# A change to a kernel

A Trainium2 kernel in raw Bass. Each change is traced through the code before it is run; then its result is given, and at the end why.

## The inputs

From the reference program:

~~~python
kernel_name = 'mk_gnn_resnorm_d2_gnn_r16_2f83c0'
~~~

The reference program's inputs, by name, type and shape:

~~~text
x: float32 [2500, 128]
src: int32 [82500]
dst: int32 [82500]
edge_attr_100: float32 [82500, 100]
edge_weight: float32 [82500]
L0_gnn_mlp_w1: float32 [6, 100, 128]
L0_gnn_mlp_b1: float32 [6, 128]
L0_gnn_mlp_w2: float32 [6, 128, 128]
L0_gnn_mlp_b2: float32 [6, 128]
L0_gnn_conv_w1: float32 [6, 128, 128]
L0_gnn_conv_w2: float32 [6, 128, 128]
L0_gnn_conv_b2: float32 [6, 128]
L0_gnn_lin_w: float32 [6, 128, 128]
L0_gnn_lin_b: float32 [6, 128]
L1_gnn_W1: float32 [3, 128, 128]
L1_gnn_b1: float32 [3, 128]
L1_gnn_W2: float32 [3, 128, 128]
L1_gnn_b2: float32 [3, 128]
L1_gnn_eps: float32 [3]
~~~

## The kernel

This version passes the check below. Parts that the changes do not touch are left out, as marked.

~~~python
import concourse.bass as bass
from concourse import mybir
from contextlib import ExitStack
import math
P = 128
N = 2500
E = 82500
F = 128
G = 100
L0 = 6
L1 = 3
TPG = 4
GE = TPG * P
S = 6
U = 18
Q = U // S
NG = -(-E // GE)
NIT = NG // U
assert NG % U == 0 and U % S == 0
EP = NG * GE
WIN = 32
KMAX = N // WIN + 1
CH = 512
NCH = -(-N // CH)
NP = NCH * CH
START_MAX = N
NCOL = N + WIN
NB = NP // P
# ... lines 29 to 34 stand in the diff
CUTOFF = 10.0
LN2 = math.log(2.0)
XCLAMP = 40.0
LN_EPS = 1e-5
EW_W1, EW_W2, EW_B1, EW_N = 0, F, 2 * F, 2 * F + 1
# ... lines 40 to 50 stand in the diff
        def psum(name, n):
            return [ctx.enter_context(nc.psum_tensor(f"{name}{i}", [P, 512], f32)) for i in range(n)]
        def sem(name):
            return ctx.enter_context(nc.semaphore(name))
        def slot_sems(name, n=S):
            return [sem(f"{name}{i}") for i in range(n)]
        hT = sb("hT", [P, NP])
        aggT = sb("aggT", [P, NP])
        ident = sb("ident", [P, P])
# ... lines 60 to 68 stand in the diff
        b2_rest = sb("b2_rest", [1, 2, F])
        b2_flat = sb("b2_flat", [1, 3, F], bf16)
        b2_parts = sb("b2_parts", [3, GE], bf16)
        node_w = sb("node_w", [P, NW_N])
        cb2_ln2 = sb("cb2_ln2", [P, 1])
# ... lines 74 to 77 left out
        base_f = sb("base_f", [P, NG])
        base_i = sb("base_i", [P, NG], i32)
        span_max = sb("span_max", [P, 1])
        span_i = sb("span_i", [P, 1], i32)
        span_s = sb("span_s", [P, 1], i32)
        passes = sb("passes", [P, 1], i32)
        counts = sb("counts", [P, NB + 1, NCOL], bf16)
        src_f = sb("src_f", [P, NG * TPG])
        scratch = counts[:, :, :].rearrange("p b n -> p (b n)").bitcast(f32)
# ... lines 87 to 92 stand in the diff
        ones_mat = sb("ones_mat", [P, P], bf16)
        rel_count = sb("rel_count", [P, BT])
# ... lines 95 to 98 left out
        attr = attr_buf[0:G]
        xT = attr_buf[:, 0:NCH, :].rearrange("p c n -> p (c n)")
        idx = sb("idx", [P, S, TPG], i32)
        rows = sb("rows", [P, S, GE])
        stage = rows[:, 0:NCH, :]
        rel_now = sb("rel_now", [P, U * TPG])
        cut_now = sb("cut_now", [P, U * TPG])
        win_now = sb("win_now", [P, WIN])
# ... lines 107 to 112 stand in the diff
        onehot = sb("onehot", [P, 2, HB * TPG, WIN])
        msg_flat = msg[:, :, :].rearrange("p b n -> p (b n)").bitcast(bf16)
        hi, mid, lo = parts = [src_hot[:, 0, :], src_hot[:, 1, :], msg_flat[:, 0:NP]]
        ps_h, ps_w, ps_a = (psum(name, 2) for name in ("ps_h", "ps_w", "ps_a"))
# ... lines 117 to 130 stand in the diff
                                                            ("mm2_", "msg_", "hot_", "agg_", "add_"))
        equal_done = slot_sems("equal_")
        exp_done = slot_sems("exp_")
        slices_set, win_set, count_slices = sem("slices_set"), sem("win_set"), sem("count_slices")
        tile_hot, tile_counted = slot_sems("tile_hot", TPG), slot_sems("tile_counted", TPG)
        count_added = sem("count_added")
        counts_ready = sem("counts_ready")
        hi_done, mid_done, lo_done, agg_sum, agg_in = (sem(s) for s in
            ("hi_done", "mid_done", "lo_done", "agg_sum", "agg_in"))
# ... lines 140 to 152 stand in the diff
        class Uses:
            def __init__(self, eng, n):
                self.eng, self.n, self.regs = eng, n, {}
            def value(self, u, scale=1, prime=1):
# ... lines 157 to 160 left out
            def wait(self, sems, u):
                self.eng.wait_ge(sems[u % S], self.value(u))
            def wait_count(self, sem, j):
                self.eng.wait_ge(sem, self.value(j * S))
            def wait_dma(self, sems, u, dmas=1):
                self.eng.wait_ge(sems[u % S], self.value(u, 16 * dmas, 0))
        def reached(c):
# ... lines 168 to 173 stand in the diff
        block = ctx.enter_context(nc.Block())
        @block.sync
        def _(sp):
# ... lines 177 to 184 stand in the diff
                    with sp.Fori(0, NIT) as it:
                        uses = Uses(sp, layer * (K * NIT) + k * NIT + it)
                        for u in range(U):
                            g = it * U + u
                            uses.wait(msg_done, u - S)
                            sp.dma_start(idx[:, u % S, :], src_d[bass.ds(g, 1)].rearrange("a p t -> (a p) t")
                                         ).then_inc(idx_in[u % S], 16)
                            if with_attr:
                                uses.wait(mm1_done, u - S)
# ... lines 194 to 215 stand in the diff
                sp.wait_ge(gin_w_free, g + 1)
                sp.dma_start(gin_w[:, :], gin_w_d[bass.ds(g, 1)].rearrange("a p t -> (a p) t")
                             ).then_inc(gin_w_in, 16)
                with sp.If(most > COUNT_MAX):
                    edge_loads(L0 + g, False)
# ... lines 221 to 239 stand in the diff
                        for u in range(U):
                            uses.wait_dma(idx_in, u)
                            uses.wait(msg_done, u - S)
# ... lines 243 to 257 stand in the diff
                pe.sem_inc(s, 1)
            def project(c, m, copied):
                pe.wait_ge(proj_copied, copied)
                for j in range(CH // P):
                    mm = pe.matmul(ps_t[c % 2][:, j * P:(j + 1) * P], hT[:, c * CH + j * P:c * CH + (j + 1) * P],
                                   m, start=True, stop=True)
                mm.then_inc(proj_done, 1)
# ... lines 265 to 269 left out
            K = load_passes(pe)
            def aggregate(uses, u, source):
                uses.wait(hot_done, u - u % HB)
                uses.wait(add_done, u - 2)
                for t in range(TPG):
                    mm = pe.matmul(ps_a[u % 2][:, 0:WIN], source[:, t * F:(t + 1) * F], onehot[:, u // HB % 2, u % HB * TPG + t, :],
                                   start=(t == 0), stop=(t == TPG - 1))
                mm.then_inc(agg_done[u % S], 1)
            def count_tile(uses, q):
# ... lines 279 to 282 left out
                for b in range(NB + 1):
                    src_side = src_hot[:, q % 2, b * P:(b + 1) * P] if b < NB else ones_mat[:, :]
                    mm = pe.matmul(ps_c[:, b * WIN:(b + 1) * WIN], src_side, dst_hot[:, j % 2, t, :],
# ... lines 286 to 295 stand in the diff
                                pe.wait_ge(b2_in, layer * (16 * TPG) + 16 * TPG)
                            if i < U:
                                uses.wait_dma(attr_in, i)
                                uses.wait(ssp_done, i - 2)
                                pe.matmul(ps_h[i % 2][:, :], edge_w[0:G, EW_W1:EW_W1 + F], attr[:, i % S, :],
                                          start=True, stop=True).then_inc(mm1_done[i % S], 1)
                            u = i - 2
                            if 0 <= u < U:
# ... lines 304 to 306 left out
                                for t in range(TPG):
                                    mm = pe.matmul(ps_w[u % 2][:, t * F:(t + 1) * F], hid[:, u % 3, t * P:(t + 1) * P],
                                                   edge_w[:, EW_W2:EW_W2 + F], start=False, stop=(t == TPG - 1))
                                mm.then_inc(mm2_done[u % S], 1)
                            u = i - 4
                            if u >= 0:
                                uses.wait(msg_done, u)
# ... lines 314 to 338 stand in the diff
                        pe.wait_ge(ln_sum, r * NCH + c + 1)
                        if c >= 2:
                            pe.wait_ge(ln_dev, r * NCH + c - 1)
                        pe.matmul(ps_h[c % 2][:, :], mean_mat[:, :], col(hT, c), start=True, stop=True
# ... lines 343 to 353 left out
            with pe.Fori(0, L1) as g:
# ... lines 355 to 365 left out
                with pe.Else():
                    for c in range(NCH):
                        for r, done in enumerate((hi_done, mid_done, lo_done)):
                            for b in range(NB):
# ... lines 370 to 376 left out
                                mm = pe.matmul(ps_t[c % 2][:, 0:reached(c)], parts[r][:, b * P:(b + 1) * P],
# ... lines 378 to 380 left out
                for c in range(NCH + 1):
# ... lines 382 to 387 left out
                    if c >= 1:
                        d = c - 1
                        pe.wait_ge(n_act, (g + L0) * NCH + d + 1)
                        if d >= 2:
                            pe.wait_ge(h_done, (g + L0) * NCH + d - 1)
                        pe.matmul(ps_w[d % 2][:, :], gin_w[:, GW_W2:GW_W2 + F], hid[:, d % 2, :],
                                  start=True, stop=True).then_inc(n_prod2, 1)
            layer_norm(1)
            for c in range(NCH):
                pe.wait_ge(ln_done, NCH + c + 1)
                project(c, ident[:, :], (L0 + L1 + 1) * NCH + c + 1)
# ... lines 399 to 442 stand in the diff
                        act.wait_ge(ln_dev, r * NCH + c + 1)
                        if c >= 2:
                            act.wait_ge(ln_var, r * NCH + c - 1)
                        act.activation(lg[:, c % 2, :], col(hT, c), ACT.Square).then_inc(ln_sq, 1)
                    if c >= 1:
# ... lines 448 to 451 left out
                        act.activation(ex[:, d % 2, :], ps_w[d % 2][:, :], ACT.Sqrt, bias=eps_col[:, :]
                                       ).then_inc(ln_std, 1)
            layer_norm(0)
            most = load_most_edges(act)
# ... lines 456 to 462 stand in the diff
                        if c < NCH:
                            act.wait_ge(proj_done, (g + (L0 + 1)) * NCH + c + 1)
                            act.copy(col(hi, c), ps_t[c % 2]).then_inc(hi_done, 1)
                        if c >= 1:
                            act.wait_ge(proj_copied, (g + (L0 + 1)) * NCH + c + 2)
                            act.copy(col(mid, c - 1), stage[:, c - 1, :]).then_inc(mid_done, 1)
                    act.wait_ge(agg_clear, g + (L0 + 1))
# ... lines 470 to 474 left out
                for c in range(NCH):
# ... lines 476 to 478 left out
                    act.activation(hid[:, c % 2, :], ps_h[c % 2][:, :], ACT.Relu,
                                   bias=gin_w[:, GW_B1:GW_B1 + 1]).then_inc(n_act, 1)
            layer_norm(1)
            for c in range(NCH):
                done = (L0 + L1 + 1) * NCH + c
# ... lines 484 to 487 left out
                act.dma_start(out_d[c * CH:c * CH + full * P, :].rearrange("(j p) f -> p j f", p=P),
                              stage[:, c, 0:full * F].rearrange("p (j f) -> p j f", f=F)).then_inc(out_done, 16)
# ... lines 490 to 493 left out
            act.wait_ge(out_done, 16 * (NCH + (1 if N % P else 0)))
        @block.vector
# ... lines 496 to 503 stand in the diff
            dve.wait_ge(pre, 1)
            grouped = dst_f[:, :].rearrange("p (g t) -> p g t", t=TPG)
            dve.tensor_reduce(base_f[:, :], grouped, AX.X, ALU.min)
# ... lines 507 to 512 stand in the diff
            dve.tensor_copy(src_f[:, :], src_i).then_inc(pre, 1)
            dve.wait_ge(ends_reduced, 1)
            dve.tensor_scalar(base_f[:, :], ends_all[:, 0, :], -1.0, None, ALU.mult).then_inc(pre, 1)
            dve.tensor_tensor(span, ends_all[:, 0, :], ends_all[:, 1, :], ALU.add).then_inc(pre, 1)
            dve.wait_ge(pre, 8)
            dve.tensor_reduce(span_max[:, :], span, AX.X, ALU.max).then_inc(pre, 1)
            dve.wait_ge(pre, 9)
            dve.tensor_copy(span_i[:, :], span_max[:, :]).then_inc(pre, 1)
            dve.wait_ge(pre, 10)
            dve.tensor_scalar(span_s[:, :], span_i[:, :], WIN.bit_length() - 1, None, ALU.arith_shift_right
                              ).then_inc(pre, 1)
            dve.wait_ge(pre, 11)
# ... lines 525 to 542 stand in the diff
                        t[:, first:first + tiles].unsqueeze(2).broadcast_to([P, tiles, WIN]))
            def match(u, signal):
                win, dst = windows_of(rel_now, u * TPG, HB * TPG)
                dve.tensor_tensor(onehot[:, u // HB % 2, :, :], win, dst, ALU.is_equal).then_inc(signal[u % S], 1)
# ... lines 547 to 566 left out
            def count_hot(uses, q):
                before = q - 2
                uses.wait_count(tile_counted[before % TPG], before // TPG)
                if q % TPG == 0:
                    win, dst = windows_of(rel_count, q, TPG)
# ... lines 572 to 574 left out
            def add_counts(uses, j, b):
# ... lines 576 to 579 left out
                dve.tensor_tensor(window, window, ps_c.rearrange("p (b w) -> p b w", w=WIN), ALU.add
                                  ).then_inc(count_added, 1)
            def iteration_slices(it, n):
# ... lines 583 to 589 stand in the diff
                    rest = b2_row[:, :] if r == 0 else b2_rest[:, r - 1, :]
                    dve.tensor_copy(b2_flat[:, r, :], rest).then_inc(b2_split, 1)
                    if r < 2:
# ... lines 593 to 600 stand in the diff
                        n = dve.snap(layer * (K * NIT) + k * NIT + it)
                        dve.wait_ge(win_set, (layer * K + k) * 2 + 2)
                        uses = Uses(dve, n)
# ... lines 604 to 609 stand in the diff
                                dve.tensor_scalar(xc[:, i % 2, :], ps_h[i % 2][:, :], edge_w[:, EW_B1:EW_B1 + 1],
                                                  XCLAMP, ALU.add, ALU.min).then_inc(clamp_done[i % S], 1)
                            u = i - 1
                            if 0 <= u < U:
                                uses.wait(log_done, u)
# ... lines 615 to 620 left out
                            if 0 <= u < U:
# ... lines 622 to 625 left out
                                dve.tensor_tensor(msg[:, u % 3, :], ps_w[u % 2][:, :], rows[:, u % S, :], ALU.mult
                                                  ).then_inc(msg_done[u % S], 1)
                                if u % HB == 0:
                                    weigh(uses, u)
                            if i in COUNT_STEP:
# ... lines 631 to 659 stand in the diff
                for c in range(NCH + 2):
                    if c < NCH:
# ... lines 662 to 664 left out
                    if c >= 2:
                        d = c - 2
                        dve.wait_ge(ln_std, r * NCH + d + 1)
                        dve.reciprocal(ex[:, d % 2, :], ex[:, d % 2, :]).then_inc(ln_inv, 1)
                        dve.wait_ge(ln_inv, r * NCH + d + 1)
                        dve.tensor_tensor(col(hT, d), col(hT, d), ex[:, d % 2, :], ALU.mult).then_inc(ln_done, 1)
                        if keep:
                            dve.wait_ge(ln_done, r * NCH + d + 1)
                            dve.tensor_copy(col(xT, d), col(hT, d)).then_inc(ln_keep, 1)
# ... lines 674 to 683 stand in the diff
            most = load_most_edges(dve)
            with dve.Fori(0, L1) as g:
                dve.wait_ge(gin_w_in, g * 16 + 16)
                dve.tensor_scalar(eps1[:, :], gin_w[:, GW_EPS:GW_EPS + 1], 1.0, None, ALU.add).then_inc(eps1_set, 1)
# ... lines 688 to 730 left out
def kernel(x, src, dst, edge_attr_100, edge_weight, L0_gnn_mlp_w1, L0_gnn_mlp_b1, L0_gnn_mlp_w2, L0_gnn_mlp_b2,
# ... lines 732 to 742 left out
    xT = np.ascontiguousarray(padded(arr(x), NP).T)
    src_g = np.ascontiguousarray(padded(arr(src), EP).reshape(NG, TPG, P).transpose(0, 2, 1))
    src_c = by_column(padded(arr(src), EP))
# ... lines 746 to 759 stand in the diff
    ident = np.eye(P, dtype=np.float32)
# ... lines 761 to 767 stand in the diff
        args.append(nc.dram_tensor(f"in_{name}", a.shape, mybir.dt.from_np(a.dtype), kind="ExternalInput").ap())
    out = nc.dram_tensor("out", (N, F), mybir.dt.float32, kind="ExternalOutput").ap()
    gnn_program(nc, *args, out)
    return run_bass_kernel_spmd(nc, [arrays], core_ids=[0]).results[0]["out"]
~~~

## The check

Each version is built for the chip and then run in the instruction-level simulator with its race detector on. The run must end, and the outputs must be finite and agree with the reference within bounds. A version can fail by a data race, a semaphore race, a deadlock, NaN or inf, wrong values, a read of memory that it has not written, or a refusal by the build. The simulator fills memory that was never written with NaN and refuses most reads of bytes that still belong to an earlier tile. The race detector takes semaphore waits and drains, with what follows from them, as order. Queue order serves between TensorE's matmuls and transposes, except in the row-tile case below; on another engine it does not order a compute instruction's write after an earlier compute instruction's read, whatever the distance. It also counts as data races, when nothing orders them, two engines on one PSUM bank and 32-partition quadrant, reads included; two matmuls from different row tiles of one tiling mode into one bank and quadrant; and two Pool instructions in which different Q7 cores both read or both write the same 16 partitions, the cores being counted from each operand's start partition. A wait on an engine's compute instruction covers its earlier compute instructions. Most reads of SBUF or PSUM bytes last written under another tensor's name are refused, padding included.

## Change 1, to the kernel above

~~~diff
--- before.py
+++ after.py
@@ -29,6 +29,8 @@
 HB = 2
 BG = NG // (L0 * NIT)
 BT = BG * TPG
+EARLY_AT = [(c + 1) * CH * NIT // N + 1 for c in range(NCH - 1)]
+assert len(set(EARLY_AT)) == NCH - 1 and EARLY_AT[-1] < NIT
 assert S % HB == 0 and U % HB == 0
 assert BG * L0 * NIT == NG and BG == Q
 COUNT_MAX = 255
@@ -40,11 +42,11 @@
 NW_CW2, NW_LIN, NW_NEXT, NW_CB2, NW_LB, NW_N = 0, F, 2 * F, 3 * F, 3 * F + 1, 3 * F + 2
 GW_W1, GW_W2, GW_B1, GW_B2, GW_EPS, GW_N = 0, F, 2 * F, 2 * F + 1, 2 * F + 2, 2 * F + 3
 COUNT_STEP = {1 + q + 2 * (q // TPG): q for q in range(BT)}
-def gnn_program(nc, xT_d, src_d, srcc_d, dst_d, ew_d, attr_d, edge_w_d, b2_d, first_w_d, node_w_d, gin_w_d, ident_d, iota_d, out_d):
+def gnn_program(nc, xT_d, src_d, srcc_d, dst_d, plan_d, ew_d, attr_d, edge_w_d, b2_d, first_w_d, node_w_d, gin_w_d, ident_d, iota_d, out_d):
     f32, i32, bf16, i16 = mybir.dt.float32, mybir.dt.int32, mybir.dt.bfloat16, mybir.dt.int16
     ACT, ALU, AX = mybir.ActivationFunctionType, mybir.AluOpType, mybir.AxisListType
     RMAX = bass.bass_isa.ReduceOp.max
-    table_d = nc.dram_tensor("node_table", [NP, F], f32, kind="Internal").ap()
+    table_d = [nc.dram_tensor(f"node_table{i}", [NP, F], f32, kind="Internal").ap() for i in range(2)]
     with ExitStack() as ctx:
         def sb(name, shape, dt=f32):
             return ctx.enter_context(nc.sbuf_tensor(name, shape, dt))
@@ -60,9 +62,13 @@
         mean_mat = sb("mean_mat", [P, P])
         ones3 = sb("ones3", [3, P], bf16)
         iota = sb("iota", [P, NP], i16)
-        half = sb("half", [P, 1])
+        half_col = sb("half_col", [P, 1])
         half_pi = sb("half_pi", [P, 1])
         eps_col = sb("eps_col", [P, 1])
+        plan = sb("plan", [P, NG + NIT])
+        early_now = sb("early_now", [P, NIT], i32)
+        slack = sb("slack", [P, 1])
+        sorted_dst = sb("sorted_dst", [P, 1])
         edge_w = sb("edge_w", [P, EW_N])
         b1_ln2 = sb("b1_ln2", [P, 1])
         b2_row = sb("b2_row", [1, F])
@@ -87,6 +93,10 @@
         dst_i, src_i, len_raw, len_mask = (scratch[:, i * NG * TPG:(i + 1) * NG * TPG] for i in range(4))
         dst_i, src_i = dst_i.bitcast(i32), src_i.bitcast(i32)
         ends, ends_all, span = (scratch[:, (4 * TPG + 2 * i) * NG:(4 * TPG + min(2 * i + 2, 5)) * NG] for i in range(3))
+        TABLES, ALL = (4 * TPG + 5) * NG, (NB + 1) * NCOL // 2
+        CLEAR_ACT = TABLES + 2 * NP
+        CLEAR_DVE = CLEAR_ACT + 5000
+        CLEAR_POOL = CLEAR_DVE + 4800
         ends, ends_all = (t.rearrange("p (a g) -> p a g", a=2) for t in (ends, ends_all))
         src_hot = sb("src_hot", [P, 2, NP], bf16)
         dst_hot = sb("dst_hot", [P, 2, TPG, WIN], bf16)
@@ -107,6 +117,7 @@
         xc = sb("xc", [P, 2, GE])
         first_w = xc[:, 1, 0:F]
         ex = sb("ex", [P, 2, GE])
+        stage_one = ex[:, 0, :]
         lg = sb("lg", [P, 2, GE])
         hid = sb("hid", [P, 3, GE])
         msg = sb("msg", [P, 3, GE])
@@ -117,14 +128,17 @@
         ps_pair = ctx.enter_context(nc.psum_tensor("ps_pair", [P, 1024], f32))
         ps_t = [ps_pair[:, 0:512], ps_pair[:, 512:1024]]
         ps_c = ps_pair[:, 0:(NB + 1) * WIN]
-        dst_in, first_in, consts_in, consts_set = sem("dst_in"), sem("first_in"), sem("consts_in"), sem("consts_set")
+        dst_in, first_in, plan_in, consts_in, consts_set = (sem(s) for s in
+            ("dst_in", "first_in", "plan_in", "consts_in", "consts_set"))
         pre = sem("pre")
         ends_reduced, cosine_done, ready = sem("ends_reduced"), sem("cosine_done"), sem("ready")
         edge_w_in, node_w_in, gin_w_in = sem("edge_w_in"), sem("node_w_in"), sem("gin_w_in")
         b2_split, b2_in = sem("b2_split"), sem("b2_in")
-        node_w_free, gin_w_free = sem("node_w_free"), sem("gin_w_free")
+        gin_w_free = sem("gin_w_free")
         b1_set, cb2_set, eps1_set = sem("b1_set"), sem("cb2_set"), sem("eps1_set")
-        table_in = slot_sems("table_in", NCH)
+        table_in = sem("table_in")
+        early_set, act_cleared, pool_cleared, dve_cleared = (sem(s) for s in
+            ("early_set", "act_cleared", "pool_cleared", "dve_cleared"))
         attr_in, idx_in, rows_in = slot_sems("attr_in"), slot_sems("idx_in"), slot_sems("rows_in")
         mm1_done, clamp_done, log_done, ssp_done = (slot_sems(s) for s in ("mm1_", "clamp_", "log_", "ssp_"))
         mm2_done, msg_done, hot_done, agg_done, add_done = (slot_sems(s) for s in
@@ -140,13 +154,13 @@
         proj_done, proj_copied = sem("proj_done"), sem("proj_copied")
         n_prod1, n_clamp, n_exp, n_act, n_ssp, n_prod2 = (sem(s) for s in
             ("n_prod1", "n_clamp", "n_exp", "n_act", "n_ssp", "n_prod2"))
-        x_in = sem("x_in")
+        x_in, h_kept = sem("x_in"), sem("h_kept")
         h_done, agg_clear, z_done = sem("h_done"), sem("agg_clear"), sem("z_done")
         ln_sum, ln_mean, ln_dev, ln_sq, ln_var, ln_std, ln_inv, ln_done, ln_keep = (sem(s) for s in
             ("ln_sum", "ln_mean", "ln_dev", "ln_sq", "ln_var", "ln_std", "ln_inv", "ln_done", "ln_keep"))
         out_done = sem("out_done")
         gate = sem("gate")
-        table_rows = table_d.rearrange("(c j p) f -> c p j f", j=CH // P, p=P)
+        table_rows = [t.rearrange("(c j p) f -> c p j f", j=CH // P, p=P) for t in table_d]
         def load_passes(eng):
             eng.wait_ge(ready, 1)
             return eng.value_load(passes[0:1, 0:1], min_val=1, max_val=KMAX)
@@ -168,6 +182,8 @@
             return min(CH, NCOL - c * CH)
         def col(t, c):
             return t[:, c * CH:(c + 1) * CH]
+        def load_early(eng, it, least=0):
+            return eng.value_load(early_now[0:1, bass.ds(it, 1)], min_val=least, max_val=NCH - 1)
         def load_most_edges(eng):
             eng.wait_ge(counts_ready, 1)
             return eng.value_load(most_edges_i[0:1, 0:1], min_val=0, max_val=COUNT_MAX + 1)
@@ -177,8 +193,19 @@
             sp.dma_start(dst_i, dst_d).then_inc(dst_in, 16)
             sp.dma_start(first_w, first_w_d).then_inc(first_in, 16)
             sp.dma_start(hT[:, :], xT_d).then_inc(first_in, 16)
+            sp.dma_start(plan[:, :], plan_d).then_inc(plan_in, 16)
             for t, s in ((len_raw, ew_d), (src_i, srcc_d), (ident, ident_d), (iota, iota_d)):
                 sp.dma_start(t[:, :], s).then_inc(consts_in, 16)
+            def edge_weights(layer):
+                sp.dma_start(edge_w[:, :], edge_w_d[bass.ds(layer, 1)].rearrange("a p t -> (a p) t")
+                             ).then_inc(edge_w_in, 16)
+                sp.dma_start(b2_row[:, :], b2_d[bass.ds(layer, 1)].rearrange("a p t -> (a p) t")
+                             ).then_inc(edge_w_in, 16)
+                sp.wait_ge(b2_split, layer * 5 + 5)
+                for t in range(TPG):
+                    sp.dma_start(b2_parts[:, t * F:(t + 1) * F], b2_flat[0:1, :, :]).then_inc(b2_in, 16)
+            sp.dma_start(node_w[:, :], node_w_d[0]).then_inc(node_w_in, 16)
+            edge_weights(0)
             K = load_passes(sp)
             def edge_loads(layer, with_attr):
                 with sp.Fori(0, K) as k:
@@ -194,22 +221,12 @@
                                 sp.dma_start(attr[:, u % S, :], attr_d[bass.ds(g, 1)].rearrange("a p t -> (a p) t")
                                              ).then_inc(attr_in[u % S], 16)
             with sp.Fori(0, L0) as layer:
-                sp.wait_ge(add_done[(U - 1) % S], layer * (K * (NIT * Q)) + 1)
-                sp.dma_start(edge_w[:, :], edge_w_d[bass.ds(layer, 1)].rearrange("a p t -> (a p) t")
-                             ).then_inc(edge_w_in, 16)
-                sp.dma_start(b2_row[:, :], b2_d[bass.ds(layer, 1)].rearrange("a p t -> (a p) t")
-                             ).then_inc(edge_w_in, 16)
-                sp.wait_ge(b2_split, layer * 5 + 5)
-                for t in range(TPG):
-                    sp.dma_start(b2_parts[:, t * F:(t + 1) * F], b2_flat[0:1, :, :]).then_inc(b2_in, 16)
-                sp.wait_ge(node_w_free, layer + 1)
-                sp.wait_ge(proj_done, layer * NCH + NCH)
-                sp.dma_start(node_w[:, :], node_w_d[bass.ds(layer, 1)].rearrange("a p t -> (a p) t")
-                             ).then_inc(node_w_in, 16)
                 edge_loads(layer, True)
+                sp.wait_ge(add_done[(U - 1) % S], (layer + 1) * (K * (NIT * Q)) + 1)
+                edge_weights(layer + 1)
             sp.wait_ge(add_done[(U - 1) % S], L0 * (K * (NIT * Q)) + 1)
             sp.dma_start(xT, xT_d).then_inc(x_in, 16)
-            sp.wait_ge(node_w_free, L0 + 1)
+            sp.wait_ge(node_w_in, 16 * (L0 + 1))
             sp.wait_ge(proj_done, (L0 + 1) * NCH)
             most = load_most_edges(sp)
             with sp.Fori(0, L1) as g:
@@ -221,19 +238,20 @@
         @block.gpsimd
         def _(pool):
             pool.memset(half_pi[:, :], math.pi / 2).then_inc(consts_set, 1)
-            pool.memset(half[:, :], 0.5).then_inc(consts_set, 1)
+            pool.memset(half_col[:, :], 0.5).then_inc(consts_set, 1)
             pool.memset(ones3[:, :], 1.0).then_inc(consts_set, 1)
             pool.memset(ones_mat[:, :], 1.0).then_inc(consts_set, 1)
             pool.memset(mean_mat[:, :], 1.0 / F).then_inc(consts_set, 1)
             pool.memset(eps_col[:, :], LN_EPS).then_inc(consts_set, 1)
+            pool.memset(scratch[:, CLEAR_DVE:CLEAR_POOL], 0.0).then_inc(pool_cleared, 1)
             pool.wait_ge(pre, 3)
             pool.partition_all_reduce(ends_all[:, :, :].rearrange("p a g -> p (a g)"),
                                       ends[:, :, :].rearrange("p a g -> p (a g)"), P, RMAX).then_inc(ends_reduced, 1)
+            pool.memset(scratch[:, CLEAR_POOL:ALL], 0.0).then_inc(pool_cleared, 1)
             K = load_passes(pool)
-            def gather(layer, tables):
-                for c in range(NCH):
-                    pool.wait_ge(table_in[c], tables * 16)
-                    pool.sem_inc(gate, 1)
+            def gather(layer, tables, half):
+                pool.wait_ge(table_in, tables * (16 * NCH))
+                pool.sem_inc(gate, 1)
                 with pool.Fori(0, K) as k:
                     with pool.Fori(0, NIT) as it:
                         uses = Uses(pool, layer * (K * NIT) + k * NIT + it)
@@ -243,15 +261,17 @@
                             pool.sem_inc(gate, 1)
                             for t in range(TPG):
                                 pool.indirect_dma_start(
-                                    out=rows[:, u % S, t * F:(t + 1) * F], out_offset=None, in_=table_d[:, :],
+                                    out=rows[:, u % S, t * F:(t + 1) * F], out_offset=None, in_=table_d[half][:, :],
                                     in_offset=bass.IndirectOffsetOnAxis(ap=idx[:, u % S, t:t + 1], axis=0),
                                 ).then_inc(rows_in[u % S], 16)
-            with pool.Fori(0, L0) as layer:
-                gather(layer, layer + 1)
+            with pool.Fori(0, L0 // 2) as pair:
+                for half in range(2):
+                    layer = pool.snap(pair * 2 + half)
+                    gather(layer, layer + 1, half)
             most = load_most_edges(pool)
             with pool.If(most > COUNT_MAX):
                 with pool.Fori(L0, L0 + L1) as layer:
-                    gather(layer, layer + 2)
+                    gather(layer, layer + 2, 0)
         @block.tensor
         def _(pe):
             for s in mm1_done + mm2_done + agg_done + tile_counted:
@@ -286,10 +306,29 @@
                                    start=(t == 0 and b % (512 // WIN) == 0), stop=(t == TPG - 1),
                                    skip_group_check=True)
                 mm.then_inc(tile_counted[t], 1)
+            def node_chunk(start, done):
+                pe.matmul(ps_h[0][:, :], node_w[:, NW_CW2:NW_CW2 + F], aggT[:, bass.ds(start, CH)],
+                          start=True, stop=True).then_inc(n_prod1, 1)
+                pe.wait_ge(n_ssp, done)
+                pe.matmul(ps_w[0][:, :], node_w[:, NW_LIN:NW_LIN + F], hid[:, 0, :], start=True, stop=True
+                          ).then_inc(n_prod2, 1)
+                pe.wait_ge(h_done, done)
+                pe.wait_ge(proj_copied, done + (NCH + 1))
+                for j in range(CH // P):
+                    mm = pe.matmul(ps_t[0][:, j * P:(j + 1) * P], hid[:, 1, j * P:(j + 1) * P],
+                                   node_w[:, NW_NEXT:NW_NEXT + F], start=True, stop=True)
+                mm.then_inc(proj_done, 1)
+            pe.wait_ge(early_set, 1)
             with pe.Fori(0, L0) as layer:
                 with pe.Fori(0, K) as k:
                     with pe.Fori(0, NIT) as it:
                         uses = Uses(pe, layer * (K * NIT) + k * NIT + it)
+                        with pe.If(load_early(pe, it) > 0):
+                            early = load_early(pe, it, 1)
+                            start = pe.snap(early * CH - CH)
+                            pe.wait_ge(node_w_in, layer * 16 + 16)
+                            uses.wait(add_done, -1)
+                            node_chunk(start, layer * NCH + early)
                         for i in range(U + 4):
                             if i == 0:
                                 pe.wait_ge(edge_w_in, layer * 32 + 32)
@@ -314,25 +353,30 @@
                                 aggregate(uses, u, msg[:, u % 3, :])
                             if i - 1 in COUNT_STEP:
                                 count_tile(uses, COUNT_STEP[i - 1])
-                pe.wait_ge(node_w_in, layer * 16 + 16)
-                pe.wait_ge(add_done[(U - 1) % S], (layer + 1) * (K * (NIT * Q)) + 1)
-                for c in range(NCH + 2):
-                    if c < NCH:
-                        if c >= 2:
-                            pe.wait_ge(n_ssp, layer * NCH + c - 1)
-                        pe.matmul(ps_h[c % 2][:, :], node_w[:, NW_CW2:NW_CW2 + F], col(aggT, c),
-                                  start=True, stop=True).then_inc(n_prod1, 1)
-                    d = c - 1
-                    if 0 <= d < NCH:
-                        pe.wait_ge(n_ssp, layer * NCH + d + 1)
-                        if d >= 2:
-                            pe.wait_ge(h_done, layer * NCH + d - 1)
-                        pe.matmul(ps_w[d % 2][:, :], node_w[:, NW_LIN:NW_LIN + F], hid[:, d % 2, :],
-                                  start=True, stop=True).then_inc(n_prod2, 1)
-                    d = c - 2
-                    if d >= 0:
-                        pe.wait_ge(h_done, layer * NCH + d + 1)
-                        project(d, node_w[:, NW_NEXT:NW_NEXT + F], layer * NCH + NCH + d + 1)
+                with pe.If(load_early(pe, NIT - 1) > 0):
+                    pe.wait_ge(node_w_in, layer * 16 + 16)
+                    pe.wait_ge(add_done[(U - 1) % S], (layer + 1) * (K * (NIT * Q)) + 1)
+                    node_chunk((NCH - 1) * CH, layer * NCH + NCH)
+                with pe.Else():
+                    pe.wait_ge(node_w_in, layer * 16 + 16)
+                    pe.wait_ge(add_done[(U - 1) % S], (layer + 1) * (K * (NIT * Q)) + 1)
+                    for c in range(NCH + 2):
+                        if c < NCH:
+                            if c >= 2:
+                                pe.wait_ge(n_ssp, layer * NCH + c - 1)
+                            pe.matmul(ps_h[c % 2][:, :], node_w[:, NW_CW2:NW_CW2 + F], col(aggT, c),
+                                      start=True, stop=True).then_inc(n_prod1, 1)
+                        d = c - 1
+                        if 0 <= d < NCH:
+                            pe.wait_ge(n_ssp, layer * NCH + d + 1)
+                            if d >= 2:
+                                pe.wait_ge(h_done, layer * NCH + d - 1)
+                            pe.matmul(ps_w[d % 2][:, :], node_w[:, NW_LIN:NW_LIN + F], hid[:, d % 2, :],
+                                      start=True, stop=True).then_inc(n_prod2, 1)
+                        d = c - 2
+                        if d >= 0:
+                            pe.wait_ge(h_done, layer * NCH + d + 1)
+                            project(d, node_w[:, NW_NEXT:NW_NEXT + F], layer * NCH + NCH + d + 1)
             def layer_norm(r):
                 for c in range(NCH + 1):
                     if c < NCH:
@@ -399,44 +443,77 @@
         @block.scalar
         def _(act):
             act.preload_act_table_set("natural_log_exp_and_others")
+            act.wait_ge(agg_clear, 1)
+            act.copy(scratch[:, TABLES:TABLES + NP], aggT[:, :]).then_inc(act_cleared, 1)
+            act.copy(scratch[:, TABLES + NP:CLEAR_ACT], aggT[:, :]).then_inc(act_cleared, 1)
             act.sem_inc(proj_copied, 2)
             for s in exp_done + log_done:
                 act.sem_inc(s, 1)
-            def project(table, c):
+            def store(rows_of_chunk, c, copies, half):
+                def to(table):
+                    act.wait_ge(proj_copied, copies + 2)
+                    act.dma_start(table_rows[table][bass.ds(c, 1)].rearrange("c p j f -> (c p) j f"),
+                                  rows_of_chunk.rearrange("p (j f) -> p j f", f=F)).then_inc(table_in, 16)
+                if isinstance(half, int):
+                    to(half)
+                else:
+                    with act.If(half > 0):
+                        to(1)
+                    with act.Else():
+                        to(0)
+            def project(table, c, half):
                 act.wait_ge(proj_done, table * NCH + c + 1)
                 act.copy(stage[:, c, :], ps_t[c % 2]).then_inc(proj_copied, 1)
-                act.wait_ge(proj_copied, table * NCH + c + 3)
-                act.dma_start(table_rows[c], stage[:, c, :].rearrange("p (j f) -> p j f", f=F)
-                              ).then_inc(table_in[c], 16)
+                store(stage[:, c, :], c, table * NCH + c + 1, half)
             for c in range(NCH):
-                project(0, c)
+                project(0, c, 0)
             act.wait_ge(consts_set, 6)
             act.wait_ge(pre, 4)
             act.activation(cut[:, :], cut[:, :], ACT.Sin, bias=half_pi[:, :], scale=-math.pi / CUTOFF
                            ).then_inc(cosine_done, 1)
             act.preload_act_table_set("natural_log_exp_and_others")
             K = load_passes(act)
+            def node_chunk(c, done, half):
+                act.wait_ge(n_clamp, done)
+                act.activation(xc[:, 0, :], xc[:, 0, :], ACT.Exp).then_inc(n_exp, 1)
+                act.wait_ge(n_exp, done)
+                act.activation(lg[:, 0, :], xc[:, 0, :], ACT.Ln, bias=half_col[:, :], scale=0.5).then_inc(n_act, 1)
+                act.wait_ge(proj_done, done + NCH)
+                act.wait_ge(table_in, (done + (NCH - 1)) * 16)
+                act.copy(stage_one, ps_t[0]).then_inc(proj_copied, 1)
+                store(stage_one, c, done + NCH, half)
+            act.wait_ge(early_set, 1)
             with act.Fori(0, L0) as layer:
+                next_half = act.snap((layer + 1) & 1)
                 with act.Fori(0, K) as k:
                     with act.Fori(0, NIT) as it:
                         uses = Uses(act, layer * (K * NIT) + k * NIT + it)
+                        with act.If(load_early(act, it) > 0):
+                            early = load_early(act, it, 1)
+                            node_chunk(act.snap(early - 1), layer * NCH + early, next_half)
                         for u in range(U):
                             uses.wait(clamp_done, u)
-                            act.activation(ex[:, u % 2, :], xc[:, u % 2, :], ACT.Exp).then_inc(exp_done[u % S], 1)
+                            act.activation(xc[:, u % 2, :], xc[:, u % 2, :], ACT.Exp).then_inc(exp_done[u % S], 1)
                             uses.wait(exp_done, u)
-                            act.activation(lg[:, u % 2, :], ex[:, u % 2, :], ACT.Ln, bias=half[:, :], scale=0.5
+                            act.activation(lg[:, u % 2, :], xc[:, u % 2, :], ACT.Ln, bias=half_col[:, :], scale=0.5
                                            ).then_inc(log_done[u % S], 1)
-                for c in range(NCH + 2):
-                    if c < NCH:
-                        act.wait_ge(n_clamp, layer * NCH + c + 1)
-                        act.activation(ex[:, c % 2, :], xc[:, c % 2, :], ACT.Exp).then_inc(n_exp, 1)
-                        act.wait_ge(n_exp, layer * NCH + c + 1)
-                        act.activation(lg[:, c % 2, :], ex[:, c % 2, :], ACT.Ln, bias=half[:, :], scale=0.5
-                                       ).then_inc(n_act, 1)
-                    if c >= 2:
-                        project(layer + 1, c - 2)
-            for c in range(NCH):
-                act.wait_ge(table_in[c], 16 * (L0 + 1))
+                with act.If(load_early(act, NIT - 1) > 0):
+                    node_chunk(NCH - 1, layer * NCH + NCH, next_half)
+                with act.Else():
+                    for c in range(NCH + 2):
+                        if c < NCH:
+                            act.wait_ge(n_clamp, layer * NCH + c + 1)
+                            act.activation(xc[:, c % 2, :], xc[:, c % 2, :], ACT.Exp).then_inc(n_exp, 1)
+                            act.wait_ge(n_exp, layer * NCH + c + 1)
+                            act.activation(lg[:, c % 2, :], xc[:, c % 2, :], ACT.Ln, bias=half_col[:, :], scale=0.5
+                                           ).then_inc(n_act, 1)
+                        if c >= 2:
+                            project(layer + 1, c - 2, next_half)
+                act.wait_ge(proj_done, layer * NCH + 2 * NCH)
+                act.wait_ge(h_kept, layer * NCH + NCH + 1)
+                act.dma_start(node_w[:, :], node_w_d[bass.ds(layer + 1, 1)].rearrange("a p t -> (a p) t")
+                              ).then_inc(node_w_in, 16)
+            act.wait_ge(table_in, (L0 + 1) * NCH * 16)
             def layer_norm(r):
                 for c in range(NCH + 1):
                     if c < NCH:
@@ -456,7 +533,7 @@
             with act.Fori(0, L1) as g:
                 with act.If(most > COUNT_MAX):
                     for c in range(NCH):
-                        project(g + (L0 + 1), c)
+                        project(g + (L0 + 1), c, 0)
                     act.sem_inc(agg_in, NCH)
                 with act.Else():
                     for c in range(NCH + 1):
@@ -496,8 +573,9 @@
         def _(dve):
             for s in clamp_done + ssp_done + msg_done + equal_done + hot_done + add_done + tile_hot + [count_added]:
                 dve.sem_inc(s, 1)
-            dve.sem_inc(node_w_free, 1)
             dve.sem_inc(gin_w_free, 1)
+            dve.sem_inc(h_kept, 1)
+            dve.memset(aggT[:, :], 0.0).then_inc(agg_clear, 1)
             dve.wait_ge(dst_in, 16)
             dst_f = rel
             dve.tensor_copy(dst_f[:, :], dst_i).then_inc(pre, 1)
@@ -507,6 +585,7 @@
             dve.tensor_reduce(ends[:, 1, :], grouped, AX.X, ALU.max).then_inc(pre, 1)
             dve.wait_ge(pre, 2)
             dve.tensor_scalar(ends[:, 0, :], base_f[:, :], -1.0, None, ALU.mult).then_inc(pre, 1)
+            dve.memset(scratch[:, CLEAR_ACT:CLEAR_DVE], 0.0).then_inc(dve_cleared, 1)
             dve.wait_ge(consts_in, 16 * 4)
             dve.tensor_scalar(cut[:, :], len_raw, 0.0, CUTOFF, ALU.max, ALU.min).then_inc(pre, 1)
             dve.tensor_scalar(len_mask, len_raw, 0.0, None, ALU.is_ge).then_inc(pre, 1)
@@ -525,18 +604,30 @@
             dve.tensor_scalar(passes[:, :], span_s[:, :], 1.0, None, ALU.add).then_inc(pre, 1)
             dve.wait_ge(pre, 12)
             dve.sem_inc(ready, 1)
+            dve.wait_ge(plan_in, 16)
+            dve.tensor_tensor(plan[:, 0:NG], base_f[:, :], plan[:, 0:NG], ALU.subtract).then_inc(pre, 1)
+            dve.tensor_scalar(sorted_dst[:, :], span_max[:, :], float(WIN), None, ALU.is_lt).then_inc(pre, 1)
+            dve.wait_ge(pre, 14)
+            dve.tensor_reduce(slack[:, :], plan[:, 0:NG], AX.X, ALU.min).then_inc(pre, 1)
+            dve.wait_ge(pre, 15)
+            dve.scalar_tensor_tensor(out=sorted_dst[:, :], in0=slack[:, :], scalar=0.0, in1=sorted_dst[:, :],
+                                     op0=ALU.is_ge, op1=ALU.mult).then_inc(pre, 1)
+            dve.wait_ge(pre, 16)
+            dve.tensor_scalar(early_now[:, :], plan[:, NG:NG + NIT], sorted_dst[:, :], None, ALU.mult
+                              ).then_inc(early_set, 1)
             dve.tensor_tensor(grouped, grouped, base_f[:, :].unsqueeze(2).broadcast_to([P, NG, TPG]),
                               ALU.subtract).then_inc(pre, 1)
             dve.scalar_tensor_tensor(out=len_raw, in0=len_raw, scalar=CUTOFF, in1=len_mask,
                                      op0=ALU.is_le, op1=ALU.mult).then_inc(pre, 1)
             dve.wait_ge(cosine_done, 1)
             dve.tensor_scalar(cut[:, :], cut[:, :], 1.0, 0.5, ALU.add, ALU.mult).then_inc(pre, 1)
-            dve.wait_ge(pre, 15)
+            dve.wait_ge(pre, 19)
             dve.tensor_tensor(cut[:, :], cut[:, :], len_raw, ALU.mult).then_inc(pre, 1)
-            dve.memset(aggT[:, :], 0.0).then_inc(agg_clear, 1)
-            dve.wait_ge(pre, 16)
-            dve.memset(scratch, 0.0).then_inc(pre, 1)
-            dve.wait_ge(pre, 17)
+            dve.wait_ge(pre, 20)
+            dve.memset(scratch[:, 0:TABLES], 0.0).then_inc(dve_cleared, 1)
+            dve.wait_ge(act_cleared, 2)
+            dve.wait_ge(pool_cleared, 2)
+            dve.wait_ge(dve_cleared, 2)
             K = load_passes(dve)
             def windows_of(t, first, tiles):
                 return (win_now[:, :].unsqueeze(1).broadcast_to([P, tiles, WIN]),
@@ -583,7 +674,7 @@
                 dve.tensor_copy(rel_now[:, :], rel[:, bass.ds(it * (U * TPG), U * TPG)]).then_inc(slices_set, 1)
                 dve.tensor_copy(cut_now[:, :], cut[:, bass.ds(it * (U * TPG), U * TPG)]).then_inc(slices_set, 1)
                 dve.wait_ge(slices_set, n * 2 + 2)
-            with dve.Fori(0, L0) as layer:
+            def prepare_edge_weights(layer):
                 dve.wait_ge(edge_w_in, layer * 32 + 32)
                 dve.tensor_scalar(b1_ln2[:, :], edge_w[:, EW_B1:EW_B1 + 1], -LN2, None, ALU.add).then_inc(b1_set, 1)
                 for r in range(3):
@@ -593,8 +684,27 @@
                         dve.wait_ge(b2_split, layer * 5 + 2 * r + 1)
                         dve.tensor_tensor(b2_rest[:, r, :], rest, b2_flat[:, r, :], ALU.subtract).then_inc(b2_split, 1)
                         dve.wait_ge(b2_split, layer * 5 + 2 * r + 2)
+            def node_chunk(start, done, next_layer=None):
+                dve.wait_ge(n_prod1, done)
+                dve.tensor_scalar(xc[:, 0, :], ps_h[0][:, :], node_w[:, NW_CB2:NW_CB2 + 1], XCLAMP, ALU.add, ALU.min
+                                  ).then_inc(n_clamp, 1)
+                dve.wait_ge(n_act, done)
+                dve.scalar_tensor_tensor(out=hid[:, 0, :], in0=ps_h[0][:, :], scalar=cb2_ln2[:, :],
+                                         in1=lg[:, 0, :], op0=ALU.add, op1=ALU.max).then_inc(n_ssp, 1)
+                dve.wait_ge(n_prod2, done)
+                dve.wait_ge(h_kept, done)
+                for out, signal in ((hid[:, 1, :], h_done), (hT[:, bass.ds(start, CH)], h_kept)):
+                    dve.scalar_tensor_tensor(out=out, in0=ps_w[0][:, :], scalar=node_w[:, NW_LB:NW_LB + 1],
+                                             in1=hT[:, bass.ds(start, CH)], op0=ALU.add, op1=ALU.add
+                                             ).then_inc(signal, 1)
+            prepare_edge_weights(0)
+            with dve.Fori(0, L0) as layer:
+                dve.wait_ge(node_w_in, layer * 16 + 16)
+                dve.tensor_scalar(cb2_ln2[:, :], node_w[:, NW_CB2:NW_CB2 + 1], -LN2, None, ALU.add
+                                  ).then_inc(cb2_set, 1)
                 with dve.Fori(0, K) as k:
                     dve.wait_ge(b1_set, layer + 1)
+                    dve.wait_ge(cb2_set, layer + 1)
                     dve.wait_ge(agg_clear, layer + 1)
                     window_starts(k, layer * K + k)
                     with dve.Fori(0, NIT) as it:
@@ -604,6 +714,9 @@
                         iteration_slices(it, n)
                         counted = dve.snap(layer * NIT + it)
                         count_slices_now(counted, n)
+                        with dve.If(load_early(dve, it) > 0):
+                            early = load_early(dve, it, 1)
+                            node_chunk(dve.snap(early * CH - CH), layer * NCH + early)
                         for i in range(U + 5):
                             if i < U:
                                 uses.wait(mm1_done, i)
@@ -631,29 +744,28 @@
                                 count_hot(uses, COUNT_STEP[i])
                             if i - 2 in COUNT_STEP and COUNT_STEP[i - 2] % TPG == TPG - 1:
                                 add_counts(uses, COUNT_STEP[i - 2] // TPG, counted)
-                dve.wait_ge(node_w_in, layer * 16 + 16)
-                dve.tensor_scalar(cb2_ln2[:, :], node_w[:, NW_CB2:NW_CB2 + 1], -LN2, None, ALU.add
-                                  ).then_inc(cb2_set, 1)
-                dve.wait_ge(cb2_set, layer + 1)
-                for c in range(NCH + 2):
-                    if c < NCH:
-                        dve.wait_ge(n_prod1, layer * NCH + c + 1)
-                        dve.tensor_scalar(xc[:, c % 2, :], ps_h[c % 2][:, :], node_w[:, NW_CB2:NW_CB2 + 1],
-                                          XCLAMP, ALU.add, ALU.min).then_inc(n_clamp, 1)
-                    if 1 <= c <= NCH:
-                        d = c - 1
-                        dve.wait_ge(n_act, layer * NCH + d + 1)
-                        dve.scalar_tensor_tensor(out=hid[:, d % 2, :], in0=ps_h[d % 2][:, :], scalar=cb2_ln2[:, :],
-                                                 in1=lg[:, d % 2, :], op0=ALU.add, op1=ALU.max).then_inc(n_ssp, 1)
-                    if c >= 2:
-                        d = c - 2
-                        dve.wait_ge(n_prod2, layer * NCH + d + 1)
-                        dve.scalar_tensor_tensor(out=col(hT, d), in0=ps_w[d % 2][:, :],
-                                                 scalar=node_w[:, NW_LB:NW_LB + 1], in1=col(hT, d),
-                                                 op0=ALU.add, op1=ALU.add).then_inc(h_done, 1)
-                dve.wait_ge(h_done, layer * NCH + NCH)
-                dve.sem_inc(node_w_free, 1)
+                with dve.If(load_early(dve, NIT - 1) > 0):
+                    node_chunk((NCH - 1) * CH, layer * NCH + NCH)
+                with dve.Else():
+                    for c in range(NCH + 2):
+                        if c < NCH:
+                            dve.wait_ge(n_prod1, layer * NCH + c + 1)
+                            dve.tensor_scalar(xc[:, c % 2, :], ps_h[c % 2][:, :], node_w[:, NW_CB2:NW_CB2 + 1],
+                                              XCLAMP, ALU.add, ALU.min).then_inc(n_clamp, 1)
+                        if 1 <= c <= NCH:
+                            d = c - 1
+                            dve.wait_ge(n_act, layer * NCH + d + 1)
+                            dve.scalar_tensor_tensor(out=hid[:, d % 2, :], in0=ps_h[d % 2][:, :], scalar=cb2_ln2[:, :],
+                                                     in1=lg[:, d % 2, :], op0=ALU.add, op1=ALU.max).then_inc(n_ssp, 1)
+                        if c >= 2:
+                            d = c - 2
+                            dve.wait_ge(n_prod2, layer * NCH + d + 1)
+                            dve.scalar_tensor_tensor(out=col(hT, d), in0=ps_w[d % 2][:, :],
+                                                     scalar=node_w[:, NW_LB:NW_LB + 1], in1=col(hT, d),
+                                                     op0=ALU.add, op1=ALU.add).then_inc(h_done, 1)
+                    dve.sem_inc(h_kept, NCH)
                 dve.memset(aggT[:, :], 0.0).then_inc(agg_clear, 1)
+                prepare_edge_weights(layer + 1)
             def layer_norm(r, keep):
                 for c in range(NCH):
                     dve.tensor_tensor(col(hT, c), col(hT, c), col(xT, c), ALU.add).then_inc(ln_sum, 1)
@@ -674,10 +786,11 @@
             uses = Uses(dve, L0 * (K * NIT))
             uses.wait_count(count_added, -1)
             dve.tensor_reduce(most_edges[:, :], counts[:, NB, 0:N], AX.X, ALU.max).then_inc(pre, 1)
-            dve.wait_ge(pre, 18)
+            dve.wait_ge(pre, 21)
             dve.tensor_scalar(most_edges_i[:, :], most_edges[:, :], float(COUNT_MAX + 1), None, ALU.min
                               ).then_inc(counts_ready, 1)
             dve.wait_ge(x_in, 16)
+            dve.wait_ge(h_kept, L0 * NCH + 1)
             dve.wait_ge(proj_done, (L0 + 1) * NCH)
             layer_norm(0, True)
             dve.wait_ge(ln_keep, NCH)
@@ -746,14 +859,21 @@
     dst_c = by_column(padded(arr(dst), EP, N))
     ew_c = by_column(padded(arr(edge_weight), EP))
     attr = np.ascontiguousarray(padded(arr(edge_attr_100), EP).reshape(NG, GE, G).transpose(0, 2, 1))
+    plan = np.zeros((P, NG + NIT), np.float32)
+    for c, it in enumerate(EARLY_AT):
+        plan[:, it * U:NG] = (c + 1) * CH
+        plan[:, NG + it] = c + 1
     w1 = np.zeros((L0, P, F), np.float32)
     w1[:, :G] = arr(L0_gnn_mlp_w1)
     edge_w = np.concatenate([w1, arr(L0_gnn_mlp_w2), arr(L0_gnn_mlp_b1)[:, :, None]], axis=2)
     first_w = np.ascontiguousarray(arr(L0_gnn_conv_w1)[0])
     next_w = np.roll(arr(L0_gnn_conv_w1), -1, axis=0)
+    edge_w = np.concatenate([edge_w, edge_w[:1]])
     b2_row = np.ascontiguousarray(arr(L0_gnn_mlp_b2)[:, None, :])
+    b2_row = np.concatenate([b2_row, b2_row[:1]])
     node_w = np.concatenate([arr(L0_gnn_conv_w2), arr(L0_gnn_lin_w), next_w, arr(L0_gnn_conv_b2)[:, :, None],
                              arr(L0_gnn_lin_b)[:, :, None]], axis=2)
+    node_w = np.concatenate([node_w, node_w[:1]])
     eps = np.ascontiguousarray(np.broadcast_to(arr(L1_gnn_eps)[:, None, None], (L1, P, 1)))
     gin_w = np.concatenate([arr(L1_gnn_W1), arr(L1_gnn_W2), arr(L1_gnn_b1)[:, :, None],
                             arr(L1_gnn_b2)[:, :, None], eps], axis=2)
@@ -761,7 +881,7 @@
     iota = np.ascontiguousarray(np.broadcast_to(np.arange(NP, dtype=np.int16), (P, NP)))
     nc = bacc.Bacc("TRN2", target_bir_lowering=False, num_devices=1)
     arrays, args = {}, []
-    for name, a in (("xT", xT), ("src", src_g), ("src_by_column", src_c), ("dst", dst_c), ("edge_len", ew_c), ("attr", attr),
+    for name, a in (("xT", xT), ("src", src_g), ("src_by_column", src_c), ("dst", dst_c), ("plan", plan), ("edge_len", ew_c), ("attr", attr),
                     ("edge_w", edge_w), ("b2_row", b2_row), ("first_w", first_w), ("node_w", node_w), ("gin_w", gin_w),
                     ("ident", ident), ("iota", iota)):
         arrays[f"in_{name}"] = a
~~~

### Trace

1. Diff in order.
 - Constants add `EARLY_AT`, `plan_d`, and two DRAM tables.
 - SBUF adds `plan`, `early_now`, `slack`, `sorted_dst`, and `half` becomes `half_col`. `stage_one` aliases `ex[:, 0, :]`. The scratch clear is split over ACT, DVE and Pool.
 - Semaphores: `table_in` becomes one semaphore, `node_w_free` goes, and `plan_in`, `early_set`, `h_kept` and the three `*_cleared` come.
 - SP: `edge_weights(layer)` is prefetched, and later `node_w` loads move to ACT.
 - Pool: `gather` takes a table half.
 - PE, ACT and DVE: `node_chunk` runs inside the edge loop under `If(load_early > 0)`, with the old tail under `Else`. Exp now works in place in `xc`.
 - DVE: the plan is computed and `prepare_edge_weights` is moved.
 - Host: `plan` is built and the weights are padded by one layer.

2. Constants. NG=162, NIT=9, NCH=5, NP=2560, NB=20. `EARLY_AT` is 4608//2500+1=2, then 4, 6, 8: four distinct values, and 8<9, so the assert holds. TABLES=21*162=3402, CLEAR_ACT=8522, CLEAR_DVE=13522, CLEAR_POOL=18322, ALL=21*2532/2=26586. The clears cover 0..26586 without overlap, and the live setup views end at 3402.

3. Is the early path taken? For destinations sorted at about 33 edges a node, iteration 2 starts at edge 18432, near node 558, above 512. Iteration 8 starts at edge 73728, near node 2234, above 2048. With spans under 32, `sorted_dst` is 1, K is 1, and `early_now` holds 1, 2, 3, 4 at iterations 2, 4, 6, 8. The input generator is not printed, but the path is built for sorted destinations.

4. Setup counts. `pre` is 12 at `ready`; plan and sorted flag make 14, slack 15, product 16, grouped 17, length 18, cosine 19, product 20. The waits 14, 15, 16, 19, 20 and later 21 agree. DVE reads `early_now` without waiting on `early_set`, but `pre` 19 and 20 come from later DVE instructions and cover it. PE and ACT wait for `early_set`.

5. Does one `table_in` mix increments? The initial table gives 80. Chunk `done`=1 waits (1+4)*16=80; `done`=2 waits 96; layer 5's last chunk, `done`=30, waits 34*16=544. Each equals everything issued before it. Pool waits (layer+1)*80, and an early store of that layer can only follow rows gathered after that wait. The wait also frees `stage_one` from the preceding store.

6. Table halves. Layer 0 gathers table 0 and writes (0+1)&1=1; layer 1 gathers 1 and writes 0; layer 5 writes 0. A table being rewritten was last gathered one layer earlier, and those rows were consumed through DVE before ACT's `n_clamp` wait.

7. PSUM. `ps_t[0]` shares its bank with `ps_c`. PE projects after `h_done`, which covers earlier DVE `add_counts`. The next `count_tile` is at i=2, behind `uses.wait(ssp_done, i - 2)`, that is ssp 0. That needs ACT's log 0, which follows ACT's copy of `ps_t[0]`. The same wait places the first `ps_w[0]` rewrite after both residual reads, since ssp 0 follows them on DVE.

8. In-place Exp: can clamp i overwrite `xc[:, i % 2]` while Ln i-2 reads it? At trip i-1 DVE waits `log_done` for u=i-2, so the read is over.

9. Weight reloads. ACT's `node_w` DMA waits `proj_done` layer*5+10 and `h_kept` layer*5+6. In `Else`, `dve.sem_inc(h_kept, NCH)` has no wait in front of it, but `proj_done` follows PE's wait on all five `h_done`. SP's `edge_weights(layer + 1)` follows the last `add_done`. DVE's next `cb2_ln2` write follows `node_w_in`, hence the earlier ssp reads. The arrays have L0+1=7 entries, so index 6 is legal.

10. Deadlock? SP's `edge_weights(0)` blocks on `b2_split` 5 before edge loads, but every input DVE's setup needs was issued above it, and DVE reaches `prepare_edge_weights(0)`. No cycle appears.

11. DVE residual step. First early trip: layer 0, it=2, early=1, start=0, done=1. `dve.wait_ge(n_prod2, done)` and `dve.wait_ge(h_kept, done)` pass; `h_kept` already holds 1. Then the loop issues two instructions with no wait between them:
 - A: `out=hid[:, 1, :]`, reading `ps_w[0]` and `in1=hT[:, bass.ds(start, CH)]`, incrementing `h_done`.
 - B: `out=hT[:, bass.ds(start, CH)]`, reading the same inputs, incrementing `h_kept`.
 Does anything order B's write of `hT[:, 0:512]` after A's read of it? Both are DVE instructions. The check says queue order outside TensorE does not order a write after an earlier read, whatever the distance. The `h_kept` wait stands before A and speaks of the previous chunk. A's own `h_done` is awaited by PE, not by DVE before B.

12. Could another edge close it? B waits on nothing that follows from A. The Trainium skill's VectorE page describes a DRAIN between DVE instructions but warns that it is not a data-visibility fence; that warning concerns read after write, and no explicit drain stands in the code. The pair recurs for chunks 2, 3, 4 and the tail chunk in each layer, with the same missing wait. The old tail wrote `hT` in place with one instruction, so this conflict is new. Values would probably still be right in execution order.

13. Remaining places: `hid[:, 0, :]` and `hid[:, 1, :]` are rewritten after `n_prod1` covers PE's older reads. The `aggT` clear follows `n_prod1` of the last chunk. `count_tile`'s own waits are left out and are not needed by step 7.

14. Weighing. Counts, tables, banks and reloads close. The open item is the write of `hT` in B against the read in A, met at the first early chunk and unordered on every schedule if the inputs are sorted. Forecast: the race detector reports a data race on `hT`. The remaining doubt is whether the inputs take the early path and whether the detector flags this adjacent pair.

Verdict before the run: it fails with a data race (chance of passing: 30 in 100).

### Result

The version failed with a semaphore race.

~~~text
SemaphoreRace: The program ends on core 0 but no engine of the core is ordered after these semaphore increments. Wait for each on core 0 before the program ends (a plain Pool drain also waits for Pool's own DMAs):
  semaphore $113 b2_in: SP (I-391) (incremented it to 400), SP (I-392) (incremented it to 416), SP (I-393) (incremented it to 432), SP (I-394) (incremented it to 448)
~~~

## Trying a fix

The message names four SP increments of `b2_in`, from 384 to 400, 416, 432 and 448, with no engine ordered after them. `edge_weights` issues TPG = 4 DMAs of 16 each, 64 a call. It runs once before the loop and then as `edge_weights(layer + 1)` in six trips: seven calls, 448. PE waits for `layer * (16 * TPG) + 16 * TPG`, at most 384 at layer 5. Moving the load ahead by one layer added the seventh set, which has no consumer. The other padded loads are closed: DVE's last `prepare_edge_weights` waits for `edge_w_in` 224, and SP waits for `node_w_in` 112. The repair can supply a wait for 448. SP after its layer loop is the place, beside the `node_w_in` wait; it leaves the edge loop and the prefetch as they are.

~~~diff
--- before.py
+++ after.py
@@ -228,4 +228,5 @@
             sp.dma_start(xT, xT_d).then_inc(x_in, 16)
             sp.wait_ge(node_w_in, 16 * (L0 + 1))
+            sp.wait_ge(b2_in, (L0 + 1) * (16 * TPG))
             sp.wait_ge(proj_done, (L0 + 1) * NCH)
             most = load_most_edges(sp)
~~~

The wait reaches exactly 448, after all seven sets, so the program's end is ordered after the four named increments. It cannot block: SP has already passed `b2_split` 35 and issued those DMAs, which wait for nothing further. No total or buffer changes. The remaining risk is the trace's step 11, the `hT` write after a read on DVE, should the first message have hidden it; a run that reached its end speaks somewhat against that. Chance of passing: 77 in 100.

The patched version passed the check.

The run confirms that a wait for 448 on SP removes the reported fault, with no second one behind it; the patched version was not run on a chip. It cures the fault, because SP now really follows the last copies. It gives up a little freedom: SP may not go on to the `gin_w` loads before the surplus `b2_parts` copies have landed. The run does not show whether the `hT` pair was executed.

## Why change 1 failed

The rule that decides the case comes from the message: some engine has to be ordered after each DMA's semaphore increment before the program ends. Before the change the loop loaded once a layer, and PE's `pe.wait_ge(b2_in, layer * (16 * TPG) + 16 * TPG)` met each load, the last one included.

The surplus `b2_parts` data has no printed reader, and SP has much left to do after it, so a wrong output on a chip is unlikely; not run.

The trace in hindsight. Step 9 stopped short. It ended at "The arrays have L0+1=7 entries, so index 6 is legal" and never asked who waits for what the seventh call increments. Step 10 followed `b2_split` but not `b2_in`. Step 14's "Counts, tables, banks and reloads close" was therefore false, though printed lines were enough to show it.

Steps 11, 12 and 14 put the fault on the two adjacent DVE instructions over `hT[:, bass.ds(start, CH)]`. The patched version has the same pair, without a wait, and passed. The data race that step 14 forecast was thus not borne out. Whether the inputs miss the early path, which step 3 could not establish, or the detector accepts the pair, no run shows. By the check's wording the pair remains doubtful if executed.

To carry over. When a per-layer load is turned into a prefetch that runs once more than its consumer, total every semaphore the extra call increments, one by one, and find what orders some engine after each final increment before the program ends. For the `b2_in` copies that took a wait for the full total. The extra `b1_set` increment on DVE has no printed wait of its own, and the patched version passed.
